# A change to a kernel

A Trainium2 kernel in raw Bass. Each change is traced through the code before it is run; then its result is given, and at the end why.

## The inputs

From the reference program:

~~~python
kernel_name = 'mk_cond_seq_d2_seqx_r8_a44a9b'
~~~

The reference program's inputs, by name, type and shape:

~~~text
x: float32 [16, 128, 128]
cond_1024: float32 [16, 128]
mask_BxS_bk1: bool [16, 128]
L0_cond_norm1_w: float32 [128]
L0_cond_film1_w: float32 [128, 256]
L0_cond_film1_b: float32 [256]
L0_cond_q_w: float32 [128, 128]
L0_cond_q_b: float32 [128]
L0_cond_k_w: float32 [128, 128]
L0_cond_k_b: float32 [128]
L0_cond_v_w: float32 [128, 128]
L0_cond_v_b: float32 [128]
L0_cond_proj_w: float32 [128, 128]
L0_cond_proj_b: float32 [128]
L0_cond_norm2_w: float32 [128]
L0_cond_film2_w: float32 [128, 256]
L0_cond_film2_b: float32 [256]
L0_cond_mlp_w1: float32 [128, 512]
L0_cond_mlp_b1: float32 [512]
L0_cond_mlp_w2: float32 [512, 128]
L0_cond_mlp_b2: float32 [128]
L1_cond_qkv_w: float32 [384, 128]
L1_cond_qkv_b: float32 [384]
L1_cond_proj_w: float32 [128, 128]
L1_cond_proj_b: float32 [128]
L1_cond_fc1_w: float32 [512, 128]
L1_cond_fc1_b: float32 [512]
L1_cond_fc2_w: float32 [128, 512]
L1_cond_fc2_b: float32 [128]
L1_cond_ada_w: float32 [768, 128]
L1_cond_ada_b: float32 [768]
~~~

## The kernel

This version passes the check below. Parts that the changes do not touch are left out, as marked.

~~~python
from contextlib import ExitStack
import concourse.bass as bass
from concourse import mybir
F32 = mybir.dt.float32
F32R = mybir.dt.float32r
BF16 = mybir.dt.bfloat16
I32 = mybir.dt.int32
ALU = mybir.AluOpType
ACT = mybir.ActivationFunctionType
AX = mybir.AxisListType
B, N, C = 16, 128, 128
H, HD = 16, 8
F = 4 * C
FC = F // C
G = 4
EPS = 1e-6
MASKED = -1e9
MASK_ROW, MAX_ROW = HD, HD + 1
SCORE_ROWS, SHIFT_ROWS = HD + 1, HD + 2
_W = [("cond", B), ("film1", 2 * C), ("film2", 2 * C), ("cols0", 16), ("q", C), ("k", C), ("vt", C),
      ("proj", C), ("x_end", 0), ("mlp1", F), ("mlp2", F), ("m_end", 0), ("ada", 6 * C),
      ("cols1", 16), ("q1", C), ("k1", C), ("v1", C), ("proj1", C), ("fc1", F), ("fc2", F)]
# ... lines 23 to 26 left out
W_ALL = _n
_R = [("proj_b", C), ("mlp_b2", C), ("proj1_b", C), ("fc2_b", C), ("gate_b", 2 * C)]
# ... lines 29 to 32 left out
R_ALL = _n
def build(nc, x, weights, rows, mask, gates, out):
    with ExitStack() as ctx:
        def sb(name, shape, dt=F32):
            return ctx.enter_context(nc.sbuf_tensor(name, shape, dt))
        def sem(name):
            return ctx.enter_context(nc.semaphore(name))
        W = sb("W", [128, W_ALL])
        R = sb("R", [128, R_ALL])
        xs = sb("xs", [N, B, C])
        xb = sb("xb", [N, B, C])
        agg = sb("agg", [N, G, 2])
        mean = sb("mean", [N, 2, B])
        rstd = sb("rstd", [N, 4, B])
# ... lines 47 to 52 left out
        ident = sb("ident", [128, 128])
        xn = [sb(f"xn{u}", [N, G, C]) for u in range(2)]
        hT = [sb(f"hT{u}", [C, G, N]) for u in range(2)]
        scale = sb("scale", [C, 4, B])
        shift = sb("shift", [C, 4, B])
        shared = sb("shared", [128, 8, G, N])
        qT, kT, v0, p0 = ([shared[:, 2 * n + u] for u in range(2)] for n in range(4))
        pT0 = [sb(f"apT{u}", [N, G, N]) for u in range(2)]
# ... lines 61 to 73 left out
        gate = sb("gate", [N, B, 2, C])
        pbias1 = sb("pbias1", [N, C])
        bcol1 = sb("bcol1", [C, N])
        gtmp = sb("gtmp", [N, G, C])
        mask_i = sb("mask_i", [128, B, N], I32)
        mask_b = sb("mask_b", [128, B, N], BF16)
        mask_ri = sb("mask_ri", [B, N], I32)
        aug = sb("aug", [B, 3, N])
        spare = sb("spare", [N, 1])
        xc = [sb(f"xc{u}", [N, C]) for u in range(2)]
        hc = [sb(f"hc{u}", [C, N]) for u in range(2)]
        q_sb = [sb(f"q_sb{u}", [128, N]) for u in range(2)]
        k_sb = [sb(f"k_sb{u}", [128, N]) for u in range(2)]
        q_pad = sb("q_pad", [128, B, 4, N])
        k_pad = sb("k_pad", [128, B, 4, N])
        vx = [sb(f"vx{u}", [N, 8 * 64]) for u in range(4)]
        nm = [sb(f"nm{u}", [N, 16]) for u in range(2)]
        nmT = [sb(f"nmT{u}", [16, N]) for u in range(2)]
        pT = [shared[:, 4 * u:4 * u + 4] for u in range(2)]
# ... lines 93 to 98 left out
        ps = ctx.enter_context(nc.psum_tensor("ps", [128, 8, 512], F32))
        def bank(i):
            return ps[:, i, :].rearrange("p (g n) -> p g n", g=G)
        def w(name, size=C, at=0):
            a = W_AT[name] + at
            return W[:, a:a + size]
        def row(name, size=C, at=0):
            a = R_AT[name] + at
            return R[:, a:a + size]
        def col(name, j):
            return w(name, 1, j)
        COL = {"q_b": 0, "k_b": 1, "v_b": 2, "n1": 3, "n2": 4, "film1": 5, "film2": 7, "mlp_b1": 9}
        COL1 = {"ada": 0, "v_b": 6, "fc1": 7, "q_b": 11, "k_b": 12}
        names = """x_in0 x_in1 x_in2 x_in3 w_film w_attn0 w_ada w_mlp0 w_block1 rows_in mask_in mask_rin gate_out gate_in y_out
            ident_ok half_ok spare_ok stats_ok film_mm film_one film_ok silu_e silu_one silu_ok
            ada_mm ada_ok gate_ok bias_mm wvp_mm wvp_ok bias_ok bcol_ok pbias_ok aug_ok aug_in maskb_ok c_vinit
            a_pow a_xn a_xb a_T a_h a_Q a_K a_V a_qT a_kT a_v a_S a_max a_exp a_PT a_pT a_PV a_rden a_res
            b_pow b_xn b_xb b_T b_h b_M1 b_gelu b_M2 b_res
            c_pow c_xb c_gp c_xc c_Tx c_h c_Q c_KV c_q c_k c_v c_qs0 c_qs1 c_ks0 c_ks1
            c_S c_max c_NT c_nm c_nms0 c_nms1 c_T c_exp c_PV c_oT c_T2 c_rden c_on c_T3 c_onT c_pr c_at c_ga c_res c_st
            d_pow d_xn d_xb d_T d_h d_M1 d_gelu d_M2 d_gm d_gp d_res""".split()
        s = {n: sem(n) for n in names}
        PER_GROUP = 2 * G + 2
        def stats_end(k, g):
            return PER_GROUP * (G * k + g + 1)
        UP = (2, 3, 0, 1)
        block = ctx.enter_context(nc.Block())
        @block.sync
        def _(sp):
            sp.dma_start(xs[:, 0:G], x[:, 0:G]).then_inc(s["x_in0"], 16)
            for n, (a, b) in enumerate((("q", "x_end"), ("ada", "q1"), ("mlp1", "m_end"), ("q1", None))):
                a, b = W_AT[a], W_AT[b] if b else W_ALL
                sp.dma_start(W[:, a:b], weights[:, a:b]).then_inc(s[("w_attn0", "w_ada", "w_mlp0", "w_block1")[n]], 16)
                if n == 0:
                    for g in range(1, 4):
                        sp.dma_start(xs[:, G * g:G * g + G], x[:, G * g:G * g + G]).then_inc(s[f"x_in{g}"], 16)
            sp.wait_ge(s["aug_ok"], 3)
            for k, (to, at) in enumerate(((q_pad, MASK_ROW), (k_pad, MASK_ROW), (k_pad, MAX_ROW))):
                for r in range(4):
                    p = 32 * r + at
                    sp.dma_start(to[p:p + 1], aug[:, k, :].unsqueeze(1).broadcast_to((B, 4, N))).then_inc(s["aug_in"], 16)
            sp.wait_ge(s["gate_ok"], 1)
            sp.dma_start(gates, gate_rows[:].rearrange("b g c -> b (g c)")).then_inc(s["gate_out"], 16)
            sp.wait_ge(s["gate_out"], 16)
            sp.dma_start(gate[:], gates.rearrange("b f -> (b f)").partition_broadcast(128)).then_inc(s["gate_in"], 16)
            def spread(to, of, b, signal):
                for r in range(4):
                    sp.dma_start(to[32 * r:32 * r + HD, b], of[b % 2][32 * r:32 * r + 32]).then_inc(s[signal + "01"[b % 2]], 16)
            def front_k(b):
                sp.wait_ge(s["c_k"], b + 1)
                spread(k_pad, k_sb, b, "c_ks")
            def front_q(b):
                sp.wait_ge(s["c_q"], b + 1)
                spread(q_pad, q_sb, b, "c_qs")
            def shift(b):
                sp.wait_ge(s["c_nm"], b + 1)
                sp.dma_start(q_pad[MAX_ROW:128:32, b], nmT[b % 2][:]).then_inc(s["c_nms" + "01"[b % 2]], 16)
            front_q(0)
            front_k(0)
            front_q(1)
            for b in range(B):
                if b + 1 < B:
                    front_k(b + 1)
                shift(b)
                if b + 2 < B:
                    front_q(b + 2)
            for n, (b, size) in enumerate(((0, G), (G, G), (2 * G, G), (3 * G, 2), (3 * G + 2, 2))):
                sp.wait_ge(s["d_res"], n + 1)
                sp.dma_start(out[:, b:b + size], xs[:, b:b + size]).then_inc(s["y_out"], 16)
            sp.wait_ge(s["y_out"], 5 * 16)
        @block.tensor
        def _(pe):
# ... lines 171 to 205 left out
            def m_norm(p, g, t_bank):
                pe.wait_ge(s[p + "xn"], g + 1)
                if g:
                    pe.wait_ge(s[p + "h"], g)
                transposes(bank(t_bank), xn[g % 2], s[p + "T"])
            def m_up(p, g, w1, h_bank, chunks=range(FC), some=slice(None)):
                for f in chunks[some]:
                    if f == chunks[0]:
                        pe.wait_ge(s[p + "h"], g + 1)
                    if g:
                        pe.wait_ge(s[p + "gelu"], FC * (g - 1) + chunks.index(f) + 1)
                    mm(ps[:, h_bank + f, :], w(w1, C, C * f), hT[g % 2][:], start=True, stop=True).then_inc(s[p + "M1"], 1)
            def m_down(p, g, w2, o_bank, js=range(G)):
                pe.wait_ge(s[p + "gelu"], FC * (g + 1))
                if p == "b_" and g:
                    pe.wait_ge(s["b_res"], g)
                if p == "d_" and g > 1:
                    pe.wait_ge(s["d_gm"], g - 1)
                for j in js:
                    for f in range(FC):
                        ins = mm(bank(o_bank)[:, j], hid[g % 2][:, f, j], w(w2, C, C * f),
                                 start=(f == 0), stop=(f == FC - 1), skip_group_check=True)
                    if j == G - 1 or (p == "d_" and j == G // 2 - 1):
                        ins.then_inc(s[p + "M2"], 1)
            def turn_x(b):
                pe.wait_ge(s["c_xc"], b + 1)
                if b:
                    pe.wait_ge(s["c_h"], b)
                if b > 1:
                    pe.wait_ge(s["c_k"], b - 1)
                    pe.wait_ge(s["c_v"], b - 1)
                nc.tensor.transpose(ps[:, 6, 0:N], xc[b % 2][:], ident[:]).then_inc(s["c_Tx"], 1)
            def project(b):
                u = b % 2
                pe.wait_ge(s["c_h"], b + 1)
                if b:
                    pe.wait_ge(s["c_q"], b)
                mm(ps[:, 7, 2 * N:3 * N], w("q1"), hc[u][:], start=True, stop=True).then_inc(s["c_Q"], 1)
                if b:
                    pe.wait_ge(s["c_k"], b)
                    pe.wait_ge(s["c_v"], b)
                mm(ps[:, 6, N:2 * N], w("k1"), hc[u][:], start=True, stop=True)
                mm(ps[:, 6, 2 * N:2 * N + C], hc[u][:], w("v1"), start=True, stop=True).then_inc(s["c_KV"], 1)
            def scores(b):
                pe.wait_ge(s["c_qs" + "01"[b % 2]], 64 * (b // 2 + 1))
                pe.wait_ge(s["c_ks" + "01"[b % 2]], 64 * (b // 2 + 1))
                if b:
                    pe.wait_ge(s["c_max"], 2 * b)
                if b > 1:
                    pe.wait_ge(s["c_exp"], 2 * (b - 2) + 1)
                for t in range(4):
                    for r in range(4):
                        some = slice(32 * r, 32 * r + SCORE_ROWS)
                        ins = mm(bank(r)[:, t], q_pad[some, b, t], k_pad[some, b, t], start=True, stop=True,
                                 skip_group_check=True)
                ins.then_inc(s["c_S"], 1)
            def scores_t(b):
                pe.wait_ge(s["c_nms" + "01"[b % 2]], 16 * (b // 2 + 1))
                if b + 1 < B:
                    pe.wait_ge(s["c_max"], 2 * (b + 1) + 1)
                else:
                    pe.wait_ge(s["c_exp"], 2 * (b - 1) + 1)
                if b == 0:
                    pe.wait_ge(s["b_res"], 4)
                else:
                    pe.wait_ge(s["c_oT"], b)
                if b > 1:
                    pe.wait_ge(s["c_onT"], b - 1)
                for t in range(4):
                    for r in range(4):
                        some = slice(32 * r, 32 * r + SHIFT_ROWS)
                        ins = mm(bank((0, 1, 4, 5)[r])[:, t], k_pad[some, b, t], q_pad[some, b, t], start=True, stop=True,
                                 skip_group_check=True)
                ins.then_inc(s["c_T"], 1)
            def turn_maxima(b):
                pe.wait_ge(s["c_max"], 2 * b + 2)
                nc.tensor.transpose(ps[0:16, 7, 3 * N:4 * N], nm[b % 2][:], ident[:]).then_inc(s["c_NT"], 1)
            def weighted(b):
                pe.wait_ge(s["c_exp"], 2 * b + 2)
                pe.wait_ge(s["c_v"], b + 1)
                v = vx[b % 4][:].rearrange("n (e j s c) -> n e j s c", e=2, j=4, s=2)
                p = pT[b % 2].rearrange("n (e s) j q -> n e j s q", e=2)
                for e in range(2):
                    for s2 in range(2):
                        for j in range(4):
                            ins = mm(ps[32 * j:32 * j + 32, 5, N * e:N * e + N], v[:, e, j, s2], p[:, e, j, s2],
                                     start=(s2 == 0), stop=(s2 == 1), skip_group_check=True)
                ins.then_inc(s["c_PV"], 1)
            def back_a(b):
                pe.wait_ge(s["c_oT"], b + 1)
                if b:
                    pe.wait_ge(s["c_at"], b)
                for e in range(2):
                    ins = nc.tensor.transpose(ps[:, 7, 128 * e:128 * e + 128], oT[b % 2][:, e], ident[:])
                ins.then_inc(s["c_T2"], 1)
            def back_b(b):
                pe.wait_ge(s["c_on"], b + 1)
                pe.wait_ge(s["c_exp"], min(2 * (b + 1) + 2, 2 * B))
                nc.tensor.transpose(ps[:, 4, 0:N], on[b % 2][:].rearrange("n h d -> n (h d)"), ident[:]).then_inc(s["c_T3"], 1)
            def back_c(b):
                pe.wait_ge(s["c_onT"], b + 1)
                pe.wait_ge(s["c_q"], min(b + 5, B))
                mm(ps[:, 7, 3 * N:3 * N + C], onT[b % 2][:], w("proj1"), start=True, stop=True).then_inc(s["c_pr"], 1)
            def step(b):
                if b < B:
                    scores(b)
                if 0 <= b - 3 < B:
                    back_b(b - 3)
                if 0 <= b - 2 < B:
                    weighted(b - 2)
                if 0 <= b - 3 < B:
                    back_c(b - 3)
                if b == B:
                    m_up("d_", 0, "fc1", 0, UP, slice(0, 2))
                if 0 <= b - 1 < B:
                    scores_t(b - 1)
                if 0 <= b - 2 < B:
                    back_a(b - 2)
                if b + 2 < B:
                    project(b + 2)
                if b + 3 < B:
                    turn_x(b + 3)
                if b < B:
                    turn_maxima(b)
            pe.wait_ge(s["w_film"], 16)
            for j in range(4):
                ins = mm(ps[:, 7, B * j:B * j + B], w(("film1", "film2")[j // 2], C, C * (j % 2)), w("cond", B),
                         start=(j == 0), stop=True, skip_group_check=True)
# ... lines 334 to 380 left out
            m_norm("b_", 3, 4)
            m_down("b_", 1, "mlp2", 5)
            pe.wait_ge(s["pbias_ok"], 1)
            turn_x(0)
            m_up("b_", 3, "mlp1", 0)
            pe.wait_ge(s["gate_ok"], 1)
            project(0)
            turn_x(1)
            m_down("b_", 2, "mlp2", 5)
            project(1)
            turn_x(2)
            m_down("b_", 3, "mlp2", 5)
            pe.wait_ge(s["c_vinit"], 8)
            pe.wait_ge(s["aug_in"], 12 * 16)
            pe.wait_ge(s["b_gelu"], FC * 4)
            for b in range(B):
                step(b)
            pe.wait_ge(s["c_v"], B)
            m_norm("d_", 0, 6)
            pe.wait_ge(s["c_max"], 2 * B)
            step(B)
# ... lines 402 to 419 left out
        def _(act):
            a = nc.scalar.activation
            act.dma_start(W[:, 0:W_AT["q"]], weights[:, 0:W_AT["q"]]).then_inc(s["w_film"], 16)
            act.dma_start(R[:, :], rows.partition_broadcast(128)).then_inc(s["rows_in"], 16)
            act.dma_start(mask_i[:], mask.rearrange("b n -> (b n)").partition_broadcast(128)).then_inc(s["mask_in"], 16)
            act.dma_start(mask_ri[:], mask).then_inc(s["mask_rin"], 16)
            act.wait_ge(s["w_film"], 16)
            a(cond_e[:], w("cond", B), ACT.Exp, scale=-1.0).then_inc(s["silu_e"], 1)
            def affine(p, g, k, src):
                act.wait_ge(s[p + "T"], g + 1)
                for j in range(G):
                    b = G * g + j
                    ins = a(hT[g % 2][:, j], src[:, j], ACT.Identity, bias=shift[:, k, b:b + 1],
                            scale=scale[:, k, b:b + 1])
                ins.then_inc(s[p + "h"], 1)
# ... lines 435 to 459 left out
            def gelus(p, g, func, bcols, bat, h_bank, chunks=range(FC), some=slice(None)):
                for f in chunks[some]:
                    act.wait_ge(s[p + "M1"], FC * g + chunks.index(f) + 1)
                    if g > 1:
                        act.wait_ge(s[p + "M2"], (g - 1) * (2 if p == "d_" else 1))
                    a(hid[g % 2][:, f], bank(h_bank + f), func, bias=col(bcols, bat + f)).then_inc(s[p + "gelu"], 1)
# ... lines 466 to 469 left out
            gelus("b_", 2, ACT.Gelu, "cols0", COL["mlp_b1"], 0)
            affine("b_", 3, 1, bank(4))
            def front_h(b):
                act.wait_ge(s["c_Tx"], b + 1)
                act.wait_ge(s["ada_ok"], 1)
                a(hc[b % 2][:], ps[:, 6, 0:N], ACT.Identity, bias=shift[:, 2, b:b + 1], scale=scale[:, 2, b:b + 1])\
                    .then_inc(s["c_h"], 1)
            def front_k(b):
                act.wait_ge(s["c_KV"], b + 1)
                a(k_sb[b % 2][:], ps[:, 6, N:2 * N], ACT.Identity, bias=col("cols1", COL1["k_b"])).then_inc(s["c_k"], 1)
            def front_v(b):
                v = ps[:, 6, 2 * N:2 * N + C].rearrange("n (a k d) -> n a k d", k=2, d=HD)
                slots = vx[b % 4][:].rearrange("n (a z) -> n a z", z=64)
                for k in range(2):
                    ins = a(slots[:, :, 48 * k:48 * k + HD], v[:, :, k], ACT.Copy)
                ins.then_inc(s["c_v"], 1)
            def weights_of(b, e):
                act.wait_ge(s["c_T"], b + 1)
                a(pT[b % 2][:, 2 * e:2 * e + 2], ps[:, 4 * e:4 * e + 2, :].rearrange("n r (t q) -> n r t q", t=4),
                  ACT.Exp, scale=HD ** -0.5).then_inc(s["c_exp"], 1)
            def turned_o(b):
                act.wait_ge(s["c_T3"], b + 1)
                a(onT[b % 2][:], ps[:, 4, 0:N], ACT.Copy).then_inc(s["c_onT"], 1)
            def back_o(b):
                act.wait_ge(s["c_PV"], b + 1)
                a(oT[b % 2][:], ps[:, 5, 0:2 * N].rearrange("p (e n) -> p e n", e=2), ACT.Copy).then_inc(s["c_oT"], 1)
            def projected(b):
                act.wait_ge(s["c_pr"], b + 1)
                if b > 1:
                    act.wait_ge(s["c_ga"], b - 1)
                a(attn[b % 2][:], ps[:, 7, 3 * N:3 * N + C], ACT.Copy).then_inc(s["c_at"], 1)
            def step(b):
                if 0 <= b - 2 < B - 1:
                    weights_of(b - 2, 1)
                if b + 2 < B:
                    front_h(b + 2)
                if 0 <= b - 3 < B:
                    turned_o(b - 3)
                if b + 1 < B:
                    front_k(b + 1)
                if 0 <= b - 2 < B:
                    back_o(b - 2)
                if b + 1 < B:
                    front_v(b + 1)
                if 0 <= b - 3 < B:
                    projected(b - 3)
                if 0 <= b - 1 < B:
                    weights_of(b - 1, 0)
            gelu = ACT.Gelu_apprx_tanh
            def d_gelus(g, some=slice(None)):
                gelus("d_", g, gelu, "cols1", COL1["fc1"], 0, UP, some)
            front_h(0)
            gelus("b_", 3, ACT.Gelu, "cols0", COL["mlp_b1"], 0)
            act.wait_ge(s["c_vinit"], 4)
            front_h(1)
            front_k(0)
            front_v(0)
            act.wait_ge(s["spare_ok"], 1)
            a(spare[:], spare[:], ACT.Exp)
            for b in range(B):
# ... lines 530 to 545 left out
        def _(dve):
            v = nc.vector
            v.memset(half[:], -0.5).then_inc(s["half_ok"], 1)
            v.memset(spare[:], 0.0).then_inc(s["spare_ok"], 1)
            def statistics(k, g):
                ok = s["stats_ok"]
                base = stats_end(k, g) - PER_GROUP
                if base:
                    dve.wait_ge(ok, base)
                for j in range(G):
                    v.bn_stats(bn[:, j], xs[:, G * g + j]).then_inc(ok, 1)
                for j in range(G):
                    dve.wait_ge(ok, base + j + 1)
# ... lines 559 to 643 left out
            def b_residual(g):
                b = G * g
                dve.wait_ge(s["b_M2"], g + 1)
                dve.wait_ge(s["b_xb"], g + 1)
                v.tensor_tensor(xs[:, b:b + G], bank(5), xb[:, b:b + G], ALU.add).then_inc(s["b_res"], 1)
                dve.wait_ge(s["b_res"], g + 1)
                statistics(2, g)
# ... lines 651 to 660 left out
            for n, j in enumerate((1, 4, 0, 3)):
                dst = scale[:, 2 + n, :] if n < 2 else shift[:, n, :]
                ins = v.tensor_scalar(dst, ps[:, 7, B * n:B * n + B], col("cols1", COL1["ada"] + j),
                                      1.0 if n < 2 else 0.0, ALU.add, ALU.add)
            ins.then_inc(s["ada_ok"], 1)
            v.tensor_tensor(gate_rows[:].rearrange("b g c -> b (g c)"), ps[0:B, 7, C:3 * C], row("gate_b", 2 * C)[0:B, :],
                            ALU.add).then_inc(s["gate_ok"], 1)
            dve.wait_ge(s["bias_mm"], 1)
            v.tensor_tensor(pbias1[:], ps[:, 6, 0:C], row("proj1_b"), ALU.add).then_inc(s["pbias_ok"], 1)
            b_residual(0)
            def front_q(b):
                dve.wait_ge(s["c_Q"], b + 1)
                dve.wait_ge(s["maskb_ok"], 1)
                v.scalar_tensor_tensor(out=q_sb[b % 2][:], in0=ps[:, 7, 2 * N:3 * N], scalar=col("cols1", COL1["q_b"]),
                                       in1=mask_b[:, b], op0=ALU.add, op1=ALU.mult).then_inc(s["c_q"], 1)
            def maxima(b):
                dve.wait_ge(s["c_S"], b + 1)
                for e in range(2):
                    v.tensor_reduce(nm[b % 2][:, 8 * e:8 * e + 8],
                                    ps[:, 2 * e:2 * e + 2, :].rearrange("n r (t k) -> n (r t) k", t=4), AX.X, ALU.max,
                                    negate=True).then_inc(s["c_max"], 1)
            def turned_max(b):
                dve.wait_ge(s["c_NT"], b + 1)
                v.tensor_copy(nmT[b % 2][:], ps[0:16, 7, 3 * N:4 * N]).then_inc(s["c_nm"], 1)
            def normalise(b):
                o = ps[:, 7, 0:256].rearrange("n (h z) -> n h z", z=16)
                dve.wait_ge(s["c_T2"], b + 1)
                v.reciprocal(rden[b % 2][:], o[:, :, HD]).then_inc(s["c_rden"], 1)
                dve.wait_ge(s["c_rden"], b + 1)
                v.tensor_tensor(on[b % 2][:], o[:, :, 0:HD], rden[b % 2][:].unsqueeze(2).broadcast_to((N, 16, HD)), ALU.mult)\
                    .then_inc(s["c_on"], 1)
            def next_statistics(b):
                dve.wait_ge(s["c_res"], b + 1)
                v.bn_stats(bn_c[:], xs[:, b]).then_inc(s["c_st"], 1)
                dve.wait_ge(s["c_st"], 4 * b + 1)
                v.bn_aggr(agg_c[:], bn_c[:]).then_inc(s["c_st"], 1)
                dve.wait_ge(s["c_st"], 4 * b + 2)
                v.tensor_scalar(var_eps[:, 3, b:b + 1], agg_c[:, 1:2], EPS, None, ALU.add).then_inc(s["c_st"], 1)
                v.tensor_copy(mean[:, 1, b:b + 1], agg_c[:, 0:1]).then_inc(s["c_st"], 1)
            def step(b):
                if b < B:
                    maxima(b)
                    turned_max(b)
                if 0 <= b - 2 < B:
                    normalise(b - 2)
                if b + 2 < B:
                    front_q(b + 2)
                if 0 <= b - 4 < B:
                    next_statistics(b - 4)
            b_residual(1)
            front_q(0)
            b_residual(2)
            front_q(1)
            step(0)
            b_residual(3)
            for b in range(1, B - 1):
                step(b)
            d_norm(0)
            step(B - 1)
# ... lines 720 to 730 left out
        def _(pool):
            p = nc.gpsimd
            p.memset(ident[:], 0.0).then_inc(s["ident_ok"], 1)
            pool.wait_ge(s["ident_ok"], 1)
            p.affine_select(out=ident[:], in_=ident[:], compare_op=ALU.not_equal, fill=1.0, base=0,
                            pattern=[[-1, 128]], channel_multiplier=1).then_inc(s["ident_ok"], 1)
            p.memset(aug[:, 2, :], 1.0).then_inc(s["aug_ok"], 1)
            def root(k, g, signal):
                if k < 3:
                    pool.wait_ge(s["stats_ok"], stats_end(k, g))
                else:
                    pool.wait_ge(s["c_st"], 4 * G * (g + 1))
                pool.wait_ge(s["half_ok"], 1)
                p.tensor_tensor(rstd[:, k, G * g:G * g + G], var_eps[:, k, G * g:G * g + G], half[:, 0:G], ALU.pow)\
                    .then_inc(signal, 1)
            def bias_add(g, bias, signal):
                b = G * g
                p.tensor_tensor(xb[:, b:b + G], xs[:, b:b + G], bias.unsqueeze(1).broadcast_to((N, G, C)), ALU.add)\
                    .then_inc(signal, 1)
            def norm(k, g, p_):
                root(k, g, s[p_ + "pow"])
                pool.wait_ge(s[p_ + "pow"], g + 1)
                if g > 1:
                    pool.wait_ge(s[p_ + "T"], g - 1)
                elif k == 1:
                    pool.wait_ge(s["a_T"], g + 3)
                for j in range(G):
                    b = G * g + j
                    ins = p.tensor_scalar(xn[g % 2][:, j], xs[:, b], rstd[:, k, b:b + 1], 0.0, ALU.mult, ALU.add)
                ins.then_inc(s[p_ + "xn"], 1)
# ... lines 761 to 769 left out
            norm(0, 3, "a_")
            bias_add(2, bias_a[:], s["a_xb"])
            bias_add(3, bias_a[:], s["a_xb"])
            for u in range(4):
                p.memset(vx[u][:], 0.0).then_inc(s["c_vinit"], 1)
            pool.wait_ge(s["c_vinit"], 4)
            for t in vx:
                for k in range(2):
                    z = t[:].rearrange("n (a z) -> n a z", z=64)[:, :, 48 * k + HD:48 * k + HD + 1]
                    ins = p.memset(z, 1.0)
                ins.then_inc(s["c_vinit"], 1)
            def next_bias(g):
                pool.wait_ge(s["a_res"], G * (g + 1))
                bias_add(g, row("mlp_b2"), s["b_xb"])
            pool.wait_ge(s["rows_in"], 16)
            norm(1, 0, "b_")
            next_bias(0)
            pool.wait_ge(s["w_ada"], 16)
            p.tensor_scalar(bcol1[:], ident[:], 0.0, col("cols1", COL1["v_b"]), ALU.mult, ALU.add).then_inc(s["bcol_ok"], 1)
            pool.wait_ge(s["mask_rin"], 16)
            p.tensor_scalar(aug[:, 0, :], mask_ri[:], 1.0, 0.0, ALU.mult, ALU.add).then_inc(s["aug_ok"], 1)
            p.tensor_scalar(aug[:, 1, :], mask_ri[:], -MASKED, MASKED, ALU.mult, ALU.add).then_inc(s["aug_ok"], 1)
            norm(1, 1, "b_")
            next_bias(1)
            pool.wait_ge(s["mask_in"], 16)
            p.tensor_scalar(mask_b[:].rearrange("p b n -> p (b n)"), mask_i[:].rearrange("p b n -> p (b n)"), 1.0, 0.0,
                            ALU.mult, ALU.add).then_inc(s["maskb_ok"], 1)
            norm(1, 2, "b_")
            next_bias(2)
            norm(1, 3, "b_")
            next_bias(3)
            def front_x(b):
                pool.wait_ge(s["c_pow"], b // G + 1)
                if b > 1:
                    pool.wait_ge(s["c_Tx"], b - 1)
                p.tensor_scalar(xc[b % 2][:], xs[:, b], mean[:, 0, b:b + 1], rstd[:, 2, b:b + 1], ALU.subtract, ALU.mult)\
                    .then_inc(s["c_xc"], 1)
            def prepare(b):
                p.tensor_tensor(gtmp[:, b % 2], gate[:, b, 0, :], pbias1[:], ALU.mult).then_inc(s["c_gp"], 1)
                pool.wait_ge(s["c_gp"], b + 1)
                p.tensor_tensor(xb[:, b], xs[:, b], gtmp[:, b % 2], ALU.add).then_inc(s["c_xb"], 1)
            def residual(b):
                pool.wait_ge(s["c_at"], b + 1)
                p.tensor_tensor(gated[b % 2][:], attn[b % 2][:], gate[:, b, 0, :], ALU.mult).then_inc(s["c_ga"], 1)
                pool.wait_ge(s["c_ga"], b + 1)
                pool.wait_ge(s["c_xb"], b + 1)
                p.tensor_tensor(xs[:, b], gated[b % 2][:], xb[:, b], ALU.add).then_inc(s["c_res"], 1)
            root(2, 0, s["c_pow"])
            for b in range(3):
                front_x(b)
            pool.wait_ge(s["gate_in"], 16)
            pool.wait_ge(s["pbias_ok"], 1)
            for b in range(B + 3):
                if b + 3 < B:
                    if (b + 3) % G == 0:
                        root(2, (b + 3) // G, s["c_pow"])
                    front_x(b + 3)
                if b < B:
                    prepare(b)
                if 0 <= b - 3 < B:
# ... lines 830 to 844 left out
def kernel(**inputs):
# ... lines 846 to 851 left out
    def columns(*vectors):
        cols = np.concatenate([v.reshape(-1, 128) for v in vectors]).T
        return np.concatenate([cols, np.zeros((128, 16 - cols.shape[1]), np.float32)], axis=1)
# ... lines 855 to 877 left out
    aps = [nc.dram_tensor(n, v.shape, mybir.dt.from_np(v.dtype), kind="ExternalInput").ap() for n, v in in_map.items()]
    gates = nc.dram_tensor("gates", (B, 2 * C), F32, kind="Internal").ap()
    out = nc.dram_tensor("out", (N, B, C), F32, kind="ExternalOutput").ap()
# ... lines 881 to 884 left out
~~~

## The check

Each version is built for the chip and then run in the instruction-level simulator with its race detector on. The run must end, and the outputs must be finite and agree with the reference within bounds. A version can fail by a data race, a semaphore race, a deadlock, NaN or inf, wrong values, a read of memory that it has not written, or a refusal by the build. The simulator fills memory that was never written with NaN and refuses most reads of bytes that still belong to an earlier tile.

## Change 1, to the kernel above

~~~diff
--- before.py
+++ after.py
@@ -16,7 +16,8 @@
 EPS = 1e-6
 MASKED = -1e9
 MASK_ROW, MAX_ROW = HD, HD + 1
-SCORE_ROWS, SHIFT_ROWS = HD + 1, HD + 2
+TILE = 32
+LEAD = 7
 _W = [("cond", B), ("film1", 2 * C), ("film2", 2 * C), ("cols0", 16), ("q", C), ("k", C), ("vt", C),
       ("proj", C), ("x_end", 0), ("mlp1", F), ("mlp2", F), ("m_end", 0), ("ada", 6 * C),
       ("cols1", 16), ("q1", C), ("k1", C), ("v1", C), ("proj1", C), ("fc1", F), ("fc2", F)]
@@ -75,18 +76,18 @@
         pbias1 = sb("pbias1", [N, C])
         bcol1 = sb("bcol1", [C, N])
         gtmp = sb("gtmp", [N, G, C])
-        mask_i = sb("mask_i", [128, B, N], I32)
+        mask_i = gate[:, 0:B // 2].rearrange("n b g c -> n (b g c)").bitcast(I32)
         mask_b = sb("mask_b", [128, B, N], BF16)
         mask_ri = sb("mask_ri", [B, N], I32)
         aug = sb("aug", [B, 3, N])
+        aug_rows = nc.dram_tensor("aug_rows", (3, B, N), F32, kind="Internal").ap()
         spare = sb("spare", [N, 1])
-        xc = [sb(f"xc{u}", [N, C]) for u in range(2)]
-        hc = [sb(f"hc{u}", [C, N]) for u in range(2)]
-        q_sb = [sb(f"q_sb{u}", [128, N]) for u in range(2)]
-        k_sb = [sb(f"k_sb{u}", [128, N]) for u in range(2)]
-        q_pad = sb("q_pad", [128, B, 4, N])
-        k_pad = sb("k_pad", [128, B, 4, N])
-        vx = [sb(f"vx{u}", [N, 8 * 64]) for u in range(4)]
+        xc = [sb(f"xc{u}", [N, C]) for u in range(4)]
+        hc = [sb(f"hc{u}", [C, G, N]) for u in range(2)]
+        q_sb, k_sb = pT0
+        q_pad = sb("q_pad", [128, 4, B, N])
+        k_pad = sb("k_pad", [128, 4, B, N])
+        vx = [sb(f"vx{u}", [N, G, 8 * 64]) for u in range(2)]
         nm = [sb(f"nm{u}", [N, 16]) for u in range(2)]
         nmT = [sb(f"nmT{u}", [16, N]) for u in range(2)]
         pT = [shared[:, 4 * u:4 * u + 4] for u in range(2)]
@@ -111,10 +112,10 @@
         COL1 = {"ada": 0, "v_b": 6, "fc1": 7, "q_b": 11, "k_b": 12}
         names = """x_in0 x_in1 x_in2 x_in3 w_film w_attn0 w_ada w_mlp0 w_block1 rows_in mask_in mask_rin gate_out gate_in y_out
             ident_ok half_ok spare_ok stats_ok film_mm film_one film_ok silu_e silu_one silu_ok
-            ada_mm ada_ok gate_ok bias_mm wvp_mm wvp_ok bias_ok bcol_ok pbias_ok aug_ok aug_in maskb_ok c_vinit
+            ada_mm ada_ok gate_ok bias_mm wvp_mm wvp_ok bias_ok bcol_ok pbias_ok pad_zero aug_ok aug_out aug_in maskb_ok c_vinit
             a_pow a_xn a_xb a_T a_h a_Q a_K a_V a_qT a_kT a_v a_S a_max a_exp a_PT a_pT a_PV a_rden a_res
             b_pow b_xn b_xb b_T b_h b_M1 b_gelu b_M2 b_res
-            c_pow c_xb c_gp c_xc c_Tx c_h c_Q c_KV c_q c_k c_v c_qs0 c_qs1 c_ks0 c_ks1
+            c_pow c_xb c_gp c_xc c_Tx c_h c_Q c_K c_V c_q c_k c_v c_qs c_ks
             c_S c_max c_NT c_nm c_nms0 c_nms1 c_T c_exp c_PV c_oT c_T2 c_rden c_on c_T3 c_onT c_pr c_at c_ga c_res c_st
             d_pow d_xn d_xb d_T d_h d_M1 d_gelu d_M2 d_gm d_gp d_res""".split()
         s = {n: sem(n) for n in names}
@@ -132,36 +133,40 @@
                 if n == 0:
                     for g in range(1, 4):
                         sp.dma_start(xs[:, G * g:G * g + G], x[:, G * g:G * g + G]).then_inc(s[f"x_in{g}"], 16)
+            sp.wait_ge(s["pad_zero"], 2)
             sp.wait_ge(s["aug_ok"], 3)
+            sp.dma_start(aug_rows.rearrange("k b n -> b k n"), aug[:]).then_inc(s["aug_out"], 16)
+            sp.wait_ge(s["aug_out"], 16)
             for k, (to, at) in enumerate(((q_pad, MASK_ROW), (k_pad, MASK_ROW), (k_pad, MAX_ROW))):
-                for r in range(4):
-                    p = 32 * r + at
-                    sp.dma_start(to[p:p + 1], aug[:, k, :].unsqueeze(1).broadcast_to((B, 4, N))).then_inc(s["aug_in"], 16)
+                sp.dma_start(to[at:128:TILE].rearrange("r t b n -> r t (b n)"),
+                             aug_rows[k].rearrange("b n -> (b n)").partition_broadcast(4).unsqueeze(1)
+                             .broadcast_to((4, 4, B * N))).then_inc(s["aug_in"], 16)
             sp.wait_ge(s["gate_ok"], 1)
             sp.dma_start(gates, gate_rows[:].rearrange("b g c -> b (g c)")).then_inc(s["gate_out"], 16)
             sp.wait_ge(s["gate_out"], 16)
+            sp.wait_ge(s["maskb_ok"], 1)
             sp.dma_start(gate[:], gates.rearrange("b f -> (b f)").partition_broadcast(128)).then_inc(s["gate_in"], 16)
-            def spread(to, of, b, signal):
+            def spread(to, of, g, signal):
                 for r in range(4):
-                    sp.dma_start(to[32 * r:32 * r + HD, b], of[b % 2][32 * r:32 * r + 32]).then_inc(s[signal + "01"[b % 2]], 16)
-            def front_k(b):
-                sp.wait_ge(s["c_k"], b + 1)
-                spread(k_pad, k_sb, b, "c_ks")
-            def front_q(b):
-                sp.wait_ge(s["c_q"], b + 1)
-                spread(q_pad, q_sb, b, "c_qs")
+                    sp.dma_start(to[TILE * r:TILE * r + HD, :, G * g:G * g + G], of[TILE * r:TILE * r + TILE])\
+                        .then_inc(s[signal], 16)
+            def spread_q(g):
+                sp.wait_ge(s["c_q"], g + 1)
+                spread(q_pad, q_sb, g, "c_qs")
+            def spread_k(g):
+                sp.wait_ge(s["c_k"], g + 1)
+                spread(k_pad, k_sb, g, "c_ks")
             def shift(b):
                 sp.wait_ge(s["c_nm"], b + 1)
-                sp.dma_start(q_pad[MAX_ROW:128:32, b], nmT[b % 2][:]).then_inc(s["c_nms" + "01"[b % 2]], 16)
-            front_q(0)
-            front_k(0)
-            front_q(1)
+                sp.dma_start(q_pad[MAX_ROW:128:TILE, :, b], nmT[b % 2][:]).then_inc(s["c_nms" + "01"[b % 2]], 16)
+            spread_q(0)
+            spread_k(0)
             for b in range(B):
-                if b + 1 < B:
-                    front_k(b + 1)
                 shift(b)
-                if b + 2 < B:
-                    front_q(b + 2)
+                if b + 3 < B and b % G == 1:
+                    spread_q(b // G + 1)
+                if b + 2 < B and b % G == 2:
+                    spread_k(b // G + 1)
             for n, (b, size) in enumerate(((0, G), (G, G), (2 * G, G), (3 * G, 2), (3 * G + 2, 2))):
                 sp.wait_ge(s["d_res"], n + 1)
                 sp.dma_start(out[:, b:b + size], xs[:, b:b + size]).then_inc(s["y_out"], 16)
@@ -229,34 +234,28 @@
                         ins.then_inc(s[p + "M2"], 1)
             def turn_x(b):
                 pe.wait_ge(s["c_xc"], b + 1)
-                if b:
-                    pe.wait_ge(s["c_h"], b)
-                if b > 1:
-                    pe.wait_ge(s["c_k"], b - 1)
-                    pe.wait_ge(s["c_v"], b - 1)
-                nc.tensor.transpose(ps[:, 6, 0:N], xc[b % 2][:], ident[:]).then_inc(s["c_Tx"], 1)
-            def project(b):
-                u = b % 2
-                pe.wait_ge(s["c_h"], b + 1)
-                if b:
-                    pe.wait_ge(s["c_q"], b)
-                mm(ps[:, 7, 2 * N:3 * N], w("q1"), hc[u][:], start=True, stop=True).then_inc(s["c_Q"], 1)
-                if b:
-                    pe.wait_ge(s["c_k"], b)
-                    pe.wait_ge(s["c_v"], b)
-                mm(ps[:, 6, N:2 * N], w("k1"), hc[u][:], start=True, stop=True)
-                mm(ps[:, 6, 2 * N:2 * N + C], hc[u][:], w("v1"), start=True, stop=True).then_inc(s["c_KV"], 1)
+                nc.tensor.transpose(ps[:, 6, N * (b % G):N * (b % G) + N], xc[b % 4][:], ident[:]).then_inc(s["c_Tx"], 1)
+            def project_q(g):
+                pe.wait_ge(s["c_h"], G * (g + 1))
+                mm(ps[:, 6, :], w("q1"), hc[g % 2][:], start=True, stop=True).then_inc(s["c_Q"], 1)
+            def project_k(g):
+                mm(ps[:, 6, :], w("k1"), hc[g % 2][:], start=True, stop=True).then_inc(s["c_K"], 1)
+            def project_v(g):
+                for j in range(G):
+                    ins = mm(bank(6)[:, j], hc[g % 2][:, j], w("v1"), start=True, stop=True, skip_group_check=True)
+                ins.then_inc(s["c_V"], 1)
             def scores(b):
-                pe.wait_ge(s["c_qs" + "01"[b % 2]], 64 * (b // 2 + 1))
-                pe.wait_ge(s["c_ks" + "01"[b % 2]], 64 * (b // 2 + 1))
+                if b % G == 0:
+                    pe.wait_ge(s["c_qs"], 64 * (b // G + 1))
+                    pe.wait_ge(s["c_ks"], 64 * (b // G + 1))
                 if b:
                     pe.wait_ge(s["c_max"], 2 * b)
                 if b > 1:
                     pe.wait_ge(s["c_exp"], 2 * (b - 2) + 1)
                 for t in range(4):
                     for r in range(4):
-                        some = slice(32 * r, 32 * r + SCORE_ROWS)
-                        ins = mm(bank(r)[:, t], q_pad[some, b, t], k_pad[some, b, t], start=True, stop=True,
+                        some = slice(TILE * r, TILE * r + TILE)
+                        ins = mm(bank(r)[:, t], q_pad[some, t, b], k_pad[some, t, b], start=True, stop=True,
                                  skip_group_check=True)
                 ins.then_inc(s["c_S"], 1)
             def scores_t(b):
@@ -273,8 +272,8 @@
                     pe.wait_ge(s["c_onT"], b - 1)
                 for t in range(4):
                     for r in range(4):
-                        some = slice(32 * r, 32 * r + SHIFT_ROWS)
-                        ins = mm(bank((0, 1, 4, 5)[r])[:, t], k_pad[some, b, t], q_pad[some, b, t], start=True, stop=True,
+                        some = slice(TILE * r, TILE * r + TILE)
+                        ins = mm(bank((0, 1, 4, 5)[r])[:, t], k_pad[some, t, b], q_pad[some, t, b], start=True, stop=True,
                                  skip_group_check=True)
                 ins.then_inc(s["c_T"], 1)
             def turn_maxima(b):
@@ -282,8 +281,8 @@
                 nc.tensor.transpose(ps[0:16, 7, 3 * N:4 * N], nm[b % 2][:], ident[:]).then_inc(s["c_NT"], 1)
             def weighted(b):
                 pe.wait_ge(s["c_exp"], 2 * b + 2)
-                pe.wait_ge(s["c_v"], b + 1)
-                v = vx[b % 4][:].rearrange("n (e j s c) -> n e j s c", e=2, j=4, s=2)
+                pe.wait_ge(s["c_v"], b // G + 1)
+                v = vx[b // G % 2][:, b % G].rearrange("n (e j s c) -> n e j s c", e=2, j=4, s=2)
                 p = pT[b % 2].rearrange("n (e s) j q -> n e j s q", e=2)
                 for e in range(2):
                     for s2 in range(2):
@@ -304,7 +303,8 @@
                 nc.tensor.transpose(ps[:, 4, 0:N], on[b % 2][:].rearrange("n h d -> n (h d)"), ident[:]).then_inc(s["c_T3"], 1)
             def back_c(b):
                 pe.wait_ge(s["c_onT"], b + 1)
-                pe.wait_ge(s["c_q"], min(b + 5, B))
+                pe.wait_ge(s["c_nm"], min(b + 3, B))
+                pe.wait_ge(s["c_on"], min(b + 1, B))
                 mm(ps[:, 7, 3 * N:3 * N + C], onT[b % 2][:], w("proj1"), start=True, stop=True).then_inc(s["c_pr"], 1)
             def step(b):
                 if b < B:
@@ -313,6 +313,20 @@
                     back_b(b - 3)
                 if 0 <= b - 2 < B:
                     weighted(b - 2)
+                if b == 0:
+                    pe.wait_ge(s["c_k"], 1)
+                    for n in range(G, LEAD + 1):
+                        turn_x(n)
+                elif b + LEAD < B:
+                    if b % G == 1:
+                        pe.wait_ge(s["c_v"], b // G + 1)
+                    elif b % G == 2:
+                        pe.wait_ge(s["c_q"], b // G + 2)
+                    elif b % G == 3:
+                        pe.wait_ge(s["c_k"], b // G + 2)
+                    else:
+                        pe.wait_ge(s["c_v"], b // G + 1)
+                    turn_x(b + LEAD)
                 if 0 <= b - 3 < B:
                     back_c(b - 3)
                 if b == B:
@@ -321,12 +335,22 @@
                     scores_t(b - 1)
                 if 0 <= b - 2 < B:
                     back_a(b - 2)
-                if b + 2 < B:
-                    project(b + 2)
-                if b + 3 < B:
-                    turn_x(b + 3)
                 if b < B:
                     turn_maxima(b)
+                if b == 0:
+                    pe.wait_ge(s["c_h"], LEAD + 1)
+                    project_v(0)
+                elif b % G and b // G + 1 < B // G:
+                    g = b // G + 1
+                    pe.wait_ge(s["c_h"], min(b + LEAD + 1, B))
+                    if b % G == 1:
+                        project_q(g)
+                    elif b % G == 2:
+                        pe.wait_ge(s["c_q"], g + 1)
+                        project_k(g)
+                    else:
+                        pe.wait_ge(s["c_k"], g + 1)
+                        project_v(g)
             pe.wait_ge(s["w_film"], 16)
             for j in range(4):
                 ins = mm(ps[:, 7, B * j:B * j + B], w(("film1", "film2")[j // 2], C, C * (j % 2)), w("cond", B),
@@ -381,21 +405,21 @@
             m_norm("b_", 3, 4)
             m_down("b_", 1, "mlp2", 5)
             pe.wait_ge(s["pbias_ok"], 1)
-            turn_x(0)
+            for b in range(G):
+                turn_x(b)
             m_up("b_", 3, "mlp1", 0)
             pe.wait_ge(s["gate_ok"], 1)
-            project(0)
-            turn_x(1)
+            project_q(0)
             m_down("b_", 2, "mlp2", 5)
-            project(1)
-            turn_x(2)
+            pe.wait_ge(s["c_q"], 1)
+            project_k(0)
             m_down("b_", 3, "mlp2", 5)
-            pe.wait_ge(s["c_vinit"], 8)
-            pe.wait_ge(s["aug_in"], 12 * 16)
+            pe.wait_ge(s["c_vinit"], 4)
+            pe.wait_ge(s["aug_in"], 3 * 16)
             pe.wait_ge(s["b_gelu"], FC * 4)
             for b in range(B):
                 step(b)
-            pe.wait_ge(s["c_v"], B)
+            pe.wait_ge(s["c_v"], B // G)
             m_norm("d_", 0, 6)
             pe.wait_ge(s["c_max"], 2 * B)
             step(B)
@@ -421,7 +445,7 @@
             a = nc.scalar.activation
             act.dma_start(W[:, 0:W_AT["q"]], weights[:, 0:W_AT["q"]]).then_inc(s["w_film"], 16)
             act.dma_start(R[:, :], rows.partition_broadcast(128)).then_inc(s["rows_in"], 16)
-            act.dma_start(mask_i[:], mask.rearrange("b n -> (b n)").partition_broadcast(128)).then_inc(s["mask_in"], 16)
+            act.dma_start(mask_i, mask.rearrange("b n -> (b n)").partition_broadcast(128)).then_inc(s["mask_in"], 16)
             act.dma_start(mask_ri[:], mask).then_inc(s["mask_rin"], 16)
             act.wait_ge(s["w_film"], 16)
             a(cond_e[:], w("cond", B), ACT.Exp, scale=-1.0).then_inc(s["silu_e"], 1)
@@ -470,16 +494,19 @@
             gelus("b_", 2, ACT.Gelu, "cols0", COL["mlp_b1"], 0)
             affine("b_", 3, 1, bank(4))
             def front_h(b):
-                act.wait_ge(s["c_Tx"], b + 1)
+                act.wait_ge(s["c_Tx"], {0: G, G: LEAD + 1}.get(b, b + 1))
                 act.wait_ge(s["ada_ok"], 1)
-                a(hc[b % 2][:], ps[:, 6, 0:N], ACT.Identity, bias=shift[:, 2, b:b + 1], scale=scale[:, 2, b:b + 1])\
-                    .then_inc(s["c_h"], 1)
-            def front_k(b):
-                act.wait_ge(s["c_KV"], b + 1)
-                a(k_sb[b % 2][:], ps[:, 6, N:2 * N], ACT.Identity, bias=col("cols1", COL1["k_b"])).then_inc(s["c_k"], 1)
-            def front_v(b):
-                v = ps[:, 6, 2 * N:2 * N + C].rearrange("n (a k d) -> n a k d", k=2, d=HD)
-                slots = vx[b % 4][:].rearrange("n (a z) -> n a z", z=64)
+                a(hc[b // G % 2][:, b % G], bank(6)[:, b % G], ACT.Identity, bias=shift[:, 2, b:b + 1],
+                  scale=scale[:, 2, b:b + 1]).then_inc(s["c_h"], 1)
+            def front_k(g):
+                act.wait_ge(s["c_K"], g + 1)
+                if g:
+                    act.wait_ge(s["c_ks"], 64 * g)
+                a(k_sb[:], bank(6), ACT.Identity, bias=col("cols1", COL1["k_b"])).then_inc(s["c_k"], 1)
+            def front_v(g):
+                act.wait_ge(s["c_V"], g + 1)
+                v = ps[:, 6, :].rearrange("n (a k d) -> n a k d", k=2, d=HD)
+                slots = vx[g % 2][:].rearrange("n b (a z) -> n (b a) z", z=64)
                 for k in range(2):
                     ins = a(slots[:, :, 48 * k:48 * k + HD], v[:, :, k], ACT.Copy)
                 ins.then_inc(s["c_v"], 1)
@@ -501,16 +528,21 @@
             def step(b):
                 if 0 <= b - 2 < B - 1:
                     weights_of(b - 2, 1)
-                if b + 2 < B:
-                    front_h(b + 2)
+                if b == 0:
+                    for n in range(G, LEAD + 1):
+                        front_h(n)
+                if b == 1:
+                    front_v(0)
+                elif b % G == 3 and b // G + 1 < B // G:
+                    front_k(b // G + 1)
+                elif b > 1 and b % G == 0 and b < B:
+                    front_v(b // G)
                 if 0 <= b - 3 < B:
                     turned_o(b - 3)
-                if b + 1 < B:
-                    front_k(b + 1)
                 if 0 <= b - 2 < B:
                     back_o(b - 2)
-                if b + 1 < B:
-                    front_v(b + 1)
+                if b and b + LEAD < B:
+                    front_h(b + LEAD)
                 if 0 <= b - 3 < B:
                     projected(b - 3)
                 if 0 <= b - 1 < B:
@@ -518,12 +550,11 @@
             gelu = ACT.Gelu_apprx_tanh
             def d_gelus(g, some=slice(None)):
                 gelus("d_", g, gelu, "cols1", COL1["fc1"], 0, UP, some)
-            front_h(0)
+            for b in range(G):
+                front_h(b)
             gelus("b_", 3, ACT.Gelu, "cols0", COL["mlp_b1"], 0)
-            act.wait_ge(s["c_vinit"], 4)
-            front_h(1)
+            act.wait_ge(s["c_vinit"], 2)
             front_k(0)
-            front_v(0)
             act.wait_ge(s["spare_ok"], 1)
             a(spare[:], spare[:], ACT.Exp)
             for b in range(B):
@@ -547,6 +578,7 @@
             v = nc.vector
             v.memset(half[:], -0.5).then_inc(s["half_ok"], 1)
             v.memset(spare[:], 0.0).then_inc(s["spare_ok"], 1)
+            v.memset(q_pad[:].rearrange("p t b n -> p (t b n)"), 0.0).then_inc(s["pad_zero"], 1)
             def statistics(k, g):
                 ok = s["stats_ok"]
                 base = stats_end(k, g) - PER_GROUP
@@ -668,11 +700,13 @@
             dve.wait_ge(s["bias_mm"], 1)
             v.tensor_tensor(pbias1[:], ps[:, 6, 0:C], row("proj1_b"), ALU.add).then_inc(s["pbias_ok"], 1)
             b_residual(0)
-            def front_q(b):
-                dve.wait_ge(s["c_Q"], b + 1)
+            def front_q(g):
+                dve.wait_ge(s["c_Q"], g + 1)
                 dve.wait_ge(s["maskb_ok"], 1)
-                v.scalar_tensor_tensor(out=q_sb[b % 2][:], in0=ps[:, 7, 2 * N:3 * N], scalar=col("cols1", COL1["q_b"]),
-                                       in1=mask_b[:, b], op0=ALU.add, op1=ALU.mult).then_inc(s["c_q"], 1)
+                if g:
+                    dve.wait_ge(s["c_qs"], 64 * g)
+                v.scalar_tensor_tensor(out=q_sb[:], in0=bank(6), scalar=col("cols1", COL1["q_b"]),
+                                       in1=mask_b[:, G * g:G * g + G], op0=ALU.add, op1=ALU.mult).then_inc(s["c_q"], 1)
             def maxima(b):
                 dve.wait_ge(s["c_S"], b + 1)
                 for e in range(2):
@@ -703,17 +737,15 @@
                     turned_max(b)
                 if 0 <= b - 2 < B:
                     normalise(b - 2)
-                if b + 2 < B:
-                    front_q(b + 2)
+                if b % G == 1 and b // G + 1 < B // G:
+                    front_q(b // G + 1)
                 if 0 <= b - 4 < B:
                     next_statistics(b - 4)
             b_residual(1)
             front_q(0)
             b_residual(2)
-            front_q(1)
-            step(0)
             b_residual(3)
-            for b in range(1, B - 1):
+            for b in range(B - 1):
                 step(b)
             d_norm(0)
             step(B - 1)
@@ -735,6 +767,7 @@
             p.affine_select(out=ident[:], in_=ident[:], compare_op=ALU.not_equal, fill=1.0, base=0,
                             pattern=[[-1, 128]], channel_multiplier=1).then_inc(s["ident_ok"], 1)
             p.memset(aug[:, 2, :], 1.0).then_inc(s["aug_ok"], 1)
+            p.memset(k_pad[:].rearrange("p t b n -> p (t b n)"), 0.0).then_inc(s["pad_zero"], 1)
             def root(k, g, signal):
                 if k < 3:
                     pool.wait_ge(s["stats_ok"], stats_end(k, g))
@@ -770,12 +803,12 @@
             norm(0, 3, "a_")
             bias_add(2, bias_a[:], s["a_xb"])
             bias_add(3, bias_a[:], s["a_xb"])
-            for u in range(4):
-                p.memset(vx[u][:], 0.0).then_inc(s["c_vinit"], 1)
-            pool.wait_ge(s["c_vinit"], 4)
+            for u in range(2):
+                p.memset(vx[u][:].rearrange("n b z -> n (b z)"), 0.0).then_inc(s["c_vinit"], 1)
+            pool.wait_ge(s["c_vinit"], 2)
             for t in vx:
                 for k in range(2):
-                    z = t[:].rearrange("n (a z) -> n a z", z=64)[:, :, 48 * k + HD:48 * k + HD + 1]
+                    z = t[:].rearrange("n b (a z) -> n (b a) z", z=64)[:, :, 48 * k + HD:48 * k + HD + 1]
                     ins = p.memset(z, 1.0)
                 ins.then_inc(s["c_vinit"], 1)
             def next_bias(g):
@@ -792,7 +825,7 @@
             norm(1, 1, "b_")
             next_bias(1)
             pool.wait_ge(s["mask_in"], 16)
-            p.tensor_scalar(mask_b[:].rearrange("p b n -> p (b n)"), mask_i[:].rearrange("p b n -> p (b n)"), 1.0, 0.0,
+            p.tensor_scalar(mask_b[:].rearrange("p b n -> p (b n)"), mask_i, 1.0, 0.0,
                             ALU.mult, ALU.add).then_inc(s["maskb_ok"], 1)
             norm(1, 2, "b_")
             next_bias(2)
@@ -800,9 +833,9 @@
             next_bias(3)
             def front_x(b):
                 pool.wait_ge(s["c_pow"], b // G + 1)
-                if b > 1:
-                    pool.wait_ge(s["c_Tx"], b - 1)
-                p.tensor_scalar(xc[b % 2][:], xs[:, b], mean[:, 0, b:b + 1], rstd[:, 2, b:b + 1], ALU.subtract, ALU.mult)\
+                if b > 3:
+                    pool.wait_ge(s["c_Tx"], b - 3)
+                p.tensor_scalar(xc[b % 4][:], xs[:, b], mean[:, 0, b:b + 1], rstd[:, 2, b:b + 1], ALU.subtract, ALU.mult)\
                     .then_inc(s["c_xc"], 1)
             def prepare(b):
                 p.tensor_tensor(gtmp[:, b % 2], gate[:, b, 0, :], pbias1[:], ALU.mult).then_inc(s["c_gp"], 1)
@@ -814,16 +847,17 @@
                 pool.wait_ge(s["c_ga"], b + 1)
                 pool.wait_ge(s["c_xb"], b + 1)
                 p.tensor_tensor(xs[:, b], gated[b % 2][:], xb[:, b], ALU.add).then_inc(s["c_res"], 1)
-            root(2, 0, s["c_pow"])
-            for b in range(3):
+            for b in range(LEAD):
+                if b % G == 0:
+                    root(2, b // G, s["c_pow"])
                 front_x(b)
             pool.wait_ge(s["gate_in"], 16)
             pool.wait_ge(s["pbias_ok"], 1)
             for b in range(B + 3):
-                if b + 3 < B:
-                    if (b + 3) % G == 0:
-                        root(2, (b + 3) // G, s["c_pow"])
-                    front_x(b + 3)
+                if b + LEAD < B:
+                    if (b + LEAD) % G == 0:
+                        root(2, (b + LEAD) // G, s["c_pow"])
+                    front_x(b + LEAD)
                 if b < B:
                     prepare(b)
                 if 0 <= b - 3 < B:
~~~

### Trace

1. The diff, hunk by hunk.
 - Constants: `SCORE_ROWS`/`SHIFT_ROWS` go; `TILE = 32`, `LEAD = 7` come.
 - Buffers: `mask_i` becomes a view of `gate`; `aug_rows` in DRAM; `xc` x4; `hc` holds 4 batches; `q_sb, k_sb = pT0`; pads become `[128, 4, B, N]`; `vx` two buffers of 4 batches.
 - Semaphores: `pad_zero`, `aug_out`, `c_K`, `c_V` new; `c_qs`, `c_ks` single.
 - SP: aug rows through DRAM, gate after `maskb_ok`, spreads per group.
 - PE: Q, K, V of a group and the turns of x share bank 6; scores use 32 rows; `back_c` waits change.
 - ACT: `front_h/k/v` regrouped. DVE: memset of `q_pad`, `front_q` per group. Pool: memset of `k_pad`, `front_x` seven ahead.

2. `mask_i`. `gate[:, 0:8]` is 8·2·128 = 2048 words, equal to B·N. The mask DMA writes it, Pool reads it after `mask_in`, and the gate DMA now sits behind `sp.wait_ge(s["maskb_ok"], 1)`. Pool reaches that conversion without any wait on SP's gate, so the alias is ordered and makes no cycle.

3. Zero padding. Does the 32-row contraction read unwritten rows or change scores? `q_pad` is memset by DVE, `k_pad` by Pool, and SP waits `pad_zero` 2 before any DMA into them. PE reads after `c_qs`/`c_ks`, which follow SP's wait. `scores(b)` now includes row 9: k side is 1.0, q side is zero until `shift(b)`. That DMA waits `c_nm` b+1, which comes through `c_NT`, `c_max` and `c_S` of the same b. The added term is 0·1, and the write follows the read.

4. Aug rows. DRAM write `[16,3,128]` to a rearranged `[16,3,128]`, then `aug_out` 16, then three reads. Destination `to[at:128:TILE]` is `[4,4,2048]`, its partition in dim 0 only; the source is `[4,4,2048]` by broadcast. PE waits 48 = 3·16, the whole total. Closed.

5. Spreads. Source `of[32r:32r+32]` runs partition, j, n; destination is `[8,4,4,128]`. Partition 4d+t goes to row d, slot t, as before with batches appended. The `shift` destination `[4,4,N]` takes nmT row 4r+t, and `nm` columns are 8e+(r,t): equal order.

6. One semaphore for several groups: can `c_qs` 64 be met by a mixture? Four DMAs add 64. `front_q(g)` waits `c_qs` 64·g before it writes `q_sb`, and `spread_q(g)` waits `c_q` g+1. Group 1's DMAs therefore start only after all of group 0's have landed. The Trainium skill's DMA engine page warns that partial counts of two DMAs mix; here only whole totals are waited for. `c_ks` has the same guard in `front_k`.

7. `pT0` reuse. Block 0's reads of `pT0` end before `a_res`; Pool's `next_bias(3)` waits `a_res` 16 ahead of `front_x(0)`, so `turn_x(0)`, `project_q(0)` and `front_q(0)` all follow. Lines 61 to 73 are unseen; no other alias is visible.

8. Bank 6, first trips. `turn_x(0..3)` follow `pbias_ok`. `front_h(0)` waits `c_Tx` 4, so no read overlaps these writes. `project_q(0)` waits `c_h` 4; `project_k(0)` waits `c_q` 1; step 0 waits `c_k` 1 and turns 4..7; `front_h(4)` waits 8; `project_v(0)` waits `c_h` 8. Step 1 waits `c_v` 1, turns 8, and `project_q(1)` waits `c_h` 9. Step 2: `c_q` 2, turn 9, `c_h` 10, `project_k(1)`. Step 3: `c_k` 2, turn 10, `c_h` 11, `project_v(1)`. Step 4: `c_v` 2, turn 11.

9. Step 5 turns 12 into bank 6 and waits only `c_v` 2 (already met) and `c_xc` 13. Could ACT still be reading turn 11 in the same bank? No `c_h` 12 wait appears. But PE step 5 first runs `scores(5)`, which waits `c_exp` 7, that is `weights_of(3, 0)`. ACT step 4 issues `front_h(11)` before `weights_of(3, 0)`. The Trainium skill's PSUM page says ScalarE's queue is strict FIFO and engine-attached increments fire on completion. `weighted(3)` adds `c_exp` 8. The read has ended; no collision.

10. Middle and last trips. Steps 5 to 7 wait `c_h` 13, 14, 15 and `c_q`/`c_k` 3. Step 8 waits `c_v` 3 and turns 15. Step 9 has no turn; `project_q(3)` waits `c_h` 16. Step 10 `c_q` 4, step 11 `c_k` 4. `front_v(3)` is ACT step 12, and PE waits `c_v` 4 before `m_norm("d_", 0, 6)`.

11. Reuse of `hc` and `vx`. `front_h(8)` writes `hc[0]` after turn 8, itself after `c_v` 1, so `project_v(0)` has read. `front_h(12)` likewise follows `c_v` 2. `front_v(2)` writes `vx[0]` after `c_V` 3 (PE step 7); `weighted(3)` was PE step 5. `c_vinit` totals 4: two zero fills, then two after ones. ACT's wait for 2 covers the zeros; columns 48k+8 are disjoint from its writes.

12. Bank 7. `back_c(b)` runs in step b+3 and waits `c_nm` b+3 (`turned_max(b+2)` read) and `c_on` b+1. ACT's earlier read is covered by `c_at` in `back_a`. `turn_maxima(b)` follows `back_a(b-2)`; DVE's `normalise(b-2)` comes after `turned_max(b)`, which waits `c_NT`. At step 2, where no `back_c` exists, `scores_t(1)` waits `c_nms1`, which follows `c_nm` 2.

13. Cycles. DVE's `front_q(1)` in step 1 needs PE's last item of step 1, which needs `front_h(8)`, `turn_x(8)` and Pool's `front_x(8)` at loop trip 1. Pool trip 3 runs `front_x(10)` before `residual(0)`, which needs `back_c(0)` in PE step 3, after `turn_x(10)`. SP trip 2 sends `shift(2)` first, then waits `c_k` 2 from ACT step 3, which needs only `c_K` 2 of PE step 2 and `c_ks` 64. `scores(4)` then finds both at 128. In the preamble, `m_down("b_", 2)` needs `b_res` 2, issued before `front_q(0)`; `b_residual(2)` follows. `root(2, 1)` needs `b_residual(1)`, already fed. No cycle.

14. Shapes and space. `ps[:, 6, :]` from `hc[..][:]` is 512 columns, one bank. `front_v` splits 512 into 32·2·8 against 32 slots of 64. SBUF changes: −8192 +1024 +3072 −2048 +8192 = +2048 bytes; the total cannot be formed from the printed lines.

15. Weighing: no fault follows from the printed code. The riskiest access is `turn_x(12)` into bank 6 beside `front_h(11)`, closed by `pe.wait_ge(s["c_exp"], 2 * (b - 2) + 1)` with ACT's order. The remaining doubt is the unseen space total and aliases. The forecast is a pass.

Verdict before the run: it passes the check (chance of passing: 83 in 100).

### Result

The version passed the check. It also gave the right result on a Trainium2 chip.

## Why change 1 passed

A near version deadlocked:

~~~text
DeadlockException: Deadlock detected!
simulate(): machine quiescent with 6 timeline(s) still parked — deadlock:
  Core 0: ACT waits for PE, PE waits for ACT.
  Core 0: ACT is stuck at I-1913 (EventSemaphore, just before kernel.py:499): c_Tx (Sem172) is 8 and must be >= 9. PE I-561 (Matmult, kernel.py:237) would add 1, but comes 37 instructions after I-521, where PE is stuck; 6 more instructions would add to it.
  Core 0: PE is stuck at I-521 (EventSemaphore, just before kernel.py:240): c_h (Sem173) is 7 and must be >= 9. ACT I-1914 (Activation, kernel.py:499) would add 1, but comes 1 instruction after I-1913, where ACT is stuck; 7 more instructions would add to it.
[cut]
~~~

From that version to this one:

~~~diff
--- before.py
+++ after.py
@@ -316,5 +316,5 @@
                 if b == 0:
                     pe.wait_ge(s["c_k"], 1)
-                    for n in range(G, LEAD):
+                    for n in range(G, LEAD + 1):
                         turn_x(n)
                 elif b + LEAD < B:
@@ -339,5 +339,5 @@
                     turn_maxima(b)
                 if b == 0:
-                    pe.wait_ge(s["c_h"], LEAD)
+                    pe.wait_ge(s["c_h"], LEAD + 1)
                     project_v(0)
                 elif b % G and b // G + 1 < B // G:
@@ -495,5 +495,5 @@
             affine("b_", 3, 1, bank(4))
             def front_h(b):
-                act.wait_ge(s["c_Tx"], {0: G, G: LEAD}.get(b, b + 1))
+                act.wait_ge(s["c_Tx"], {0: G, G: LEAD + 1}.get(b, b + 1))
                 act.wait_ge(s["ada_ok"], 1)
                 a(hc[b // G % 2][:, b % G], bank(6)[:, b % G], ACT.Identity, bias=shift[:, 2, b:b + 1],
@@ -530,5 +530,5 @@
                     weights_of(b - 2, 1)
                 if b == 0:
-                    for n in range(G, LEAD):
+                    for n in range(G, LEAD + 1):
                         front_h(n)
                 if b == 1:
~~~

It holds because each batch's turn is issued exactly once. The preamble turns 0 to 3, step 0 turns `range(G, LEAD + 1)`, that is 4 to 7, and from step 1 `turn_x(b + LEAD)` turns 8 to 15: 4 + 4 + 8 = 16. ACT splits `front_h` the same way, so `c_Tx` and `c_h` both count batches. That seam at batch 7 could most easily have broken.

The near version had `range(G, LEAD)` on both engines, so batch 7 was skipped on both. After step 0 both counts stood at 7; `turn_x(8)` in step 1 raised `c_Tx` to 8. `front_h(8)` waits for `b + 1` = 9, while PE's `min(b + LEAD + 1, B)` = 9 waits before `project_q(1)`, with `c_h` at 7. The message shows just these values: `c_Tx` 8 of 9, `c_h` 7 of 9. The next turn that would add to `c_Tx` is in PE's step 2, behind PE's own wait.

In this version `project_v(0)` waits for `c_h` 8, and step 1 finds `c_Tx` 9 and then `c_h` 9. The deciding rule comes from the code: these counts wait for the number of batches, so one missing batch leaves every later wait for the full number short.

The trace in hindsight. Step 8 decided it: it ran the turns 4 to 7, then 8, against `c_h` 8 and `c_h` 9, exactly where the near version fell short; steps 10 and 13 carried this to the last group and through the waits between engines. Step 9's close on `c_exp` 7 recounts correctly, as does step 14's growth of 2048 bytes. Steps 7 and 14 left open aliases in unprinted lines and the unseen SBUF total. The pass shows that the allocation fits and that no such alias spoiled this run.

To carry over. When a software-pipelined lead splits a loop into a prologue and a steady part, list the indices that each engine issues on both sides of the seam and compare their count with the semaphore values that the first steady trip awaits.
